# Placement of the first chunk's transposed-row copies on VectorE and ScalarE inside the one-hot lookup loop of a DLRM tower

A Trainium2 kernel in raw Bass, reviewed for correctness before it was run.

## The reference

~~~python
import numpy as np
import jax
import jax.numpy as jnp
def _softmax(x, axis=-1):
    return jax.nn.softmax(x, axis=axis)
def _gelu(x):
    return jax.nn.gelu(x, approximate=True)
def _silu(x):
    return jax.nn.silu(x)
def _sigmoid(x):
    return jax.nn.sigmoid(x)
def _layernorm(x, axis=-1, eps=1e-05):
    m = jnp.mean(x, axis=axis, keepdims=True)
    v = jnp.var(x, axis=axis, keepdims=True)
    return (x - m) / jnp.sqrt(v + eps)
def _scatter_add(tgt, idx, src, axis=0):
    return tgt.at[idx].add(src)
def _segment_sum(src, seg, n):
    return jax.ops.segment_sum(src, seg, n)
kernel_name = 'mk_dlrm_tower_d1_rec_r8_925983'
def setup_inputs(seed: int=0):
    np.random.seed(seed)
    _w = jnp.asarray
    def _rec_inputs():
        import jax
        import jax.numpy as jnp
        _tk = jax.random.key(seed)
        dense_ctx = jax.random.normal(jax.random.fold_in(_tk, 190), (512, 16), jnp.float32)
        ids = jnp.stack([jax.random.randint(jax.random.fold_in(_tk, 200 + f), (512,), 0, v, jnp.int32) for f, v in enumerate([12500, 125000, 12500, 1250, 1250, 1000, 1250, 1000, 1250, 1250, 1250, 12500, 12500, 12500, 12500, 1000, 1000, 1000, 1000, 1250, 1000, 12500, 1250, 1000, 1250, 1000, 1000])], axis=1)
        tbl_0 = 0.05 * jax.random.normal(jax.random.fold_in(_tk, 500 + 0), (12500, 128), jnp.float32)
        tbl_1 = 0.05 * jax.random.normal(jax.random.fold_in(_tk, 500 + 1), (125000, 128), jnp.float32)
        tbl_2 = 0.05 * jax.random.normal(jax.random.fold_in(_tk, 500 + 2), (12500, 128), jnp.float32)
        tbl_3 = 0.05 * jax.random.normal(jax.random.fold_in(_tk, 500 + 3), (1250, 128), jnp.float32)
        tbl_4 = 0.05 * jax.random.normal(jax.random.fold_in(_tk, 500 + 4), (1250, 128), jnp.float32)
        tbl_5 = 0.05 * jax.random.normal(jax.random.fold_in(_tk, 500 + 5), (1000, 128), jnp.float32)
        tbl_6 = 0.05 * jax.random.normal(jax.random.fold_in(_tk, 500 + 6), (1250, 128), jnp.float32)
        tbl_7 = 0.05 * jax.random.normal(jax.random.fold_in(_tk, 500 + 7), (1000, 128), jnp.float32)
        tbl_8 = 0.05 * jax.random.normal(jax.random.fold_in(_tk, 500 + 8), (1250, 128), jnp.float32)
        tbl_9 = 0.05 * jax.random.normal(jax.random.fold_in(_tk, 500 + 9), (1250, 128), jnp.float32)
        tbl_10 = 0.05 * jax.random.normal(jax.random.fold_in(_tk, 500 + 10), (1250, 128), jnp.float32)
        tbl_11 = 0.05 * jax.random.normal(jax.random.fold_in(_tk, 500 + 11), (12500, 128), jnp.float32)
        tbl_12 = 0.05 * jax.random.normal(jax.random.fold_in(_tk, 500 + 12), (12500, 128), jnp.float32)
        tbl_13 = 0.05 * jax.random.normal(jax.random.fold_in(_tk, 500 + 13), (12500, 128), jnp.float32)
        tbl_14 = 0.05 * jax.random.normal(jax.random.fold_in(_tk, 500 + 14), (12500, 128), jnp.float32)
        tbl_15 = 0.05 * jax.random.normal(jax.random.fold_in(_tk, 500 + 15), (1000, 128), jnp.float32)
        tbl_16 = 0.05 * jax.random.normal(jax.random.fold_in(_tk, 500 + 16), (1000, 128), jnp.float32)
        tbl_17 = 0.05 * jax.random.normal(jax.random.fold_in(_tk, 500 + 17), (1000, 128), jnp.float32)
        tbl_18 = 0.05 * jax.random.normal(jax.random.fold_in(_tk, 500 + 18), (1000, 128), jnp.float32)
        tbl_19 = 0.05 * jax.random.normal(jax.random.fold_in(_tk, 500 + 19), (1250, 128), jnp.float32)
        tbl_20 = 0.05 * jax.random.normal(jax.random.fold_in(_tk, 500 + 20), (1000, 128), jnp.float32)
        tbl_21 = 0.05 * jax.random.normal(jax.random.fold_in(_tk, 500 + 21), (12500, 128), jnp.float32)
        tbl_22 = 0.05 * jax.random.normal(jax.random.fold_in(_tk, 500 + 22), (1250, 128), jnp.float32)
        tbl_23 = 0.05 * jax.random.normal(jax.random.fold_in(_tk, 500 + 23), (1000, 128), jnp.float32)
        tbl_24 = 0.05 * jax.random.normal(jax.random.fold_in(_tk, 500 + 24), (1250, 128), jnp.float32)
        tbl_25 = 0.05 * jax.random.normal(jax.random.fold_in(_tk, 500 + 25), (1000, 128), jnp.float32)
        tbl_26 = 0.05 * jax.random.normal(jax.random.fold_in(_tk, 500 + 26), (1000, 128), jnp.float32)
        _rk = jax.random.fold_in(_tk, 7)
        W_top1 = 0.0521996 * jax.random.normal(jax.random.fold_in(_tk, 801), (367, 512), jnp.float32)
        W_top2 = 0.0441942 * jax.random.normal(jax.random.fold_in(_tk, 802), (512, 256), jnp.float32)
        W_top3 = 0.0625 * jax.random.normal(jax.random.fold_in(_tk, 803), (256, 1), jnp.float32)
        b_top1 = jnp.zeros((512,), jnp.float32)
        b_top2 = jnp.zeros((256,), jnp.float32)
        return (dense_ctx, ids, tbl_0, tbl_1, tbl_2, tbl_3, tbl_4, tbl_5, tbl_6, tbl_7, tbl_8, tbl_9, tbl_10, tbl_11, tbl_12, tbl_13, tbl_14, tbl_15, tbl_16, tbl_17, tbl_18, tbl_19, tbl_20, tbl_21, tbl_22, tbl_23, tbl_24, tbl_25, tbl_26, W_top1, b_top1, W_top2, b_top2, W_top3)
    dense_ctx, ids, tbl_0, tbl_1, tbl_2, tbl_3, tbl_4, tbl_5, tbl_6, tbl_7, tbl_8, tbl_9, tbl_10, tbl_11, tbl_12, tbl_13, tbl_14, tbl_15, tbl_16, tbl_17, tbl_18, tbl_19, tbl_20, tbl_21, tbl_22, tbl_23, tbl_24, tbl_25, tbl_26, W_top1, b_top1, W_top2, b_top2, W_top3 = _rec_inputs()
    def _L0_rec_setup():
        import jax, jax.numpy as jnp
        import numpy as np
        def _tri_indices(num_feas):
            return np.array([i * num_feas + j for j in range(1, num_feas) for i in range(j)], dtype=np.int32)
        key = jax.random.key(seed)
        batch, num_feas, embed_dim = (2048, 27, 128)
        inputs = jax.random.normal(key, (batch, num_feas, embed_dim), dtype=jnp.float32)
        return {'inputs': inputs, 'num_feas': num_feas}
    _L0_rec_all = _L0_rec_setup()
    _L0_rec_in = {k: v for k, v in _L0_rec_all.items() if k in ()}
    del _L0_rec_all
    return {'dense_ctx': dense_ctx, 'ids': ids, 'tbl_0': tbl_0, 'tbl_1': tbl_1, 'tbl_2': tbl_2, 'tbl_3': tbl_3, 'tbl_4': tbl_4, 'tbl_5': tbl_5, 'tbl_6': tbl_6, 'tbl_7': tbl_7, 'tbl_8': tbl_8, 'tbl_9': tbl_9, 'tbl_10': tbl_10, 'tbl_11': tbl_11, 'tbl_12': tbl_12, 'tbl_13': tbl_13, 'tbl_14': tbl_14, 'tbl_15': tbl_15, 'tbl_16': tbl_16, 'tbl_17': tbl_17, 'tbl_18': tbl_18, 'tbl_19': tbl_19, 'tbl_20': tbl_20, 'tbl_21': tbl_21, 'tbl_22': tbl_22, 'tbl_23': tbl_23, 'tbl_24': tbl_24, 'tbl_25': tbl_25, 'tbl_26': tbl_26, 'W_top1': W_top1, 'b_top1': b_top1, 'W_top2': W_top2, 'b_top2': b_top2, 'W_top3': W_top3}
def reference(dense_ctx, ids, tbl_0, tbl_1, tbl_2, tbl_3, tbl_4, tbl_5, tbl_6, tbl_7, tbl_8, tbl_9, tbl_10, tbl_11, tbl_12, tbl_13, tbl_14, tbl_15, tbl_16, tbl_17, tbl_18, tbl_19, tbl_20, tbl_21, tbl_22, tbl_23, tbl_24, tbl_25, tbl_26, W_top1, b_top1, W_top2, b_top2, W_top3):
    import jax
    import jax.numpy as jnp
    def _L0_rec_ref(inputs, num_feas):
        import jax, jax.numpy as jnp
        import numpy as np
        def _tri_indices(num_feas):
            return np.array([i * num_feas + j for j in range(1, num_feas) for i in range(j)], dtype=np.int32)
        dot = jnp.einsum('bnd,bmd->bnm', inputs, inputs)
        idx = jnp.asarray(_tri_indices(num_feas))
        flat = dot.reshape(inputs.shape[0], num_feas * num_feas)
        return flat[:, idx]
    e = jnp.stack([tbl_0[ids[:, 0]], tbl_1[ids[:, 1]], tbl_2[ids[:, 2]], tbl_3[ids[:, 3]], tbl_4[ids[:, 4]], tbl_5[ids[:, 5]], tbl_6[ids[:, 6]], tbl_7[ids[:, 7]], tbl_8[ids[:, 8]], tbl_9[ids[:, 9]], tbl_10[ids[:, 10]], tbl_11[ids[:, 11]], tbl_12[ids[:, 12]], tbl_13[ids[:, 13]], tbl_14[ids[:, 14]], tbl_15[ids[:, 15]], tbl_16[ids[:, 16]], tbl_17[ids[:, 17]], tbl_18[ids[:, 18]], tbl_19[ids[:, 19]], tbl_20[ids[:, 20]], tbl_21[ids[:, 21]], tbl_22[ids[:, 22]], tbl_23[ids[:, 23]], tbl_24[ids[:, 24]], tbl_25[ids[:, 25]], tbl_26[ids[:, 26]]], axis=1)
    z = _L0_rec_ref(e, 27)
    z = z.reshape(z.shape[0], -1)
    h = jnp.concatenate([z, dense_ctx], axis=1)
    h = jnp.maximum(h @ W_top1 + b_top1, 0.0)
    h = jnp.maximum(h @ W_top2 + b_top2, 0.0)
    y = h @ W_top3
    return y
_drawn_inputs = setup_inputs
def setup_inputs(seed=0):
    import zlib
    import numpy as np
    out = dict(_drawn_inputs(seed))
    spreads = {'b_top1': (0.0, 0.1), 'b_top2': (0.0, 0.1)}
    factors = {}
    for name, (base, spread) in spreads.items():
        noise = np.random.default_rng([zlib.crc32(name.encode()), seed]).standard_normal(out[name].shape)
        drawn = base * np.exp(spread * noise) if base else spread * noise
        out[name] = jnp.asarray(drawn.astype(out[name].dtype))
    for name, factor in factors.items():
        out[name] = (out[name] * factor).astype(out[name].dtype)
    return out
~~~

## The kernel before

This version deadlocked:

~~~text
DeadlockException: Deadlock detected!
simulate(): machine quiescent with 15 timeline(s) still parked — deadlock:
  core 0 I-103: parked on SemWait { wait: SyncWait { sync_type: semaphore, id: 144, ant_name: Some("acc_read"), wait_mode: sem_ge_imm, wait_value: Some(15), wait_reg: None }, receive_overhead_ns: 0 }
  core 0 I-1434: parked on SemWait { wait: SyncWait { sync_type: semaphore, id: 140, ant_name: Some("act_part"), wait_mode: sem_ge_imm, wait_value: Some(11), wait_reg: None }, receive_overhead_ns: 7 }
  core 0 I-1436: parked on DeviceAcquire { device: Engine { engine: DVE, component: WAIT_STAGE }, role: OTHER, parts: DeviceParts { mask: 65535, mode: 0 } }
  core 0 I-1438: parked on DeviceAcquire { device: Engine { engine: DVE, component: WAIT_STAGE }, role: OTHER, parts: DeviceParts { mask: 65535, mode: 0 } }
  core 0 I-1581: parked on SemWait { wait: SyncWait { sync_type: semaphore, id: 138, ant_name: Some("bcast_done"), wait_mode: sem_ge_imm, wait_value: Some(6), wait_reg: None }, receive_overhead_ns: 4 }
  core 0 I-1703: parked on SemWait { wait: SyncWait { sync_type: semaphore, id: 96, ant_name: Some("barrier_Pool_Activation_PE_DVE_SP_gather"), wait_mode: sem_ge_imm, wait_value: Some(4), wait_reg: None }, receive_overhead_ns: 8 }
  core 0 I-481: parked on DeviceAcquire { device: Engine { engine: PE, component: WAIT_STAGE }, role: OTHER, parts: DeviceParts { mask: 65535, mode: 0 } }
[cut]
~~~

~~~python
from contextlib import ExitStack
import numpy as np
import concourse.bass as bass
from concourse import mybir
F32 = mybir.dt.float32
F16 = mybir.dt.float16
BF16 = mybir.dt.bfloat16
U32 = mybir.dt.uint32
ALU = mybir.AluOpType
ACT = mybir.ActivationFunctionType
P = 128
Q = 32
NQ = P // Q
BANK = 512
ONE_HOT_VOCAB = 1000
MAX_ONE_HOT = 8
VP = 125
VQ = ONE_HOT_VOCAB // VP
FULL_DMA = VP // 16 * 16
def pair_groups(nf, nd):
    groups, j1, extra = [], nf, nd
    while j1 > 1:
        w = j1 - 1
        rows = min((P - extra) // w, j1 - 1)
        groups.append((j1 - rows, j1, w))
        j1 -= rows
        extra = 0
    return groups[::-1]
def runs(features):
    out = []
    for i, f in enumerate(features):
        if out and out[-1][1] + out[-1][2] == f:
            out[-1][2] += 1
        else:
            out.append([i, f, 1])
    return out
def build(nc, dense_ctx, ids, tables, w_top1, b_top1, w_top2, b_top2, w_top3, consts, y):
    B, NF = ids.shape
    D = tables[0].shape[1]
    ND = dense_ctx.shape[1]
    N1, N2 = w_top1.shape[1], w_top2.shape[1]
    M1, M2 = N1 // P, N2 // P
    CH = B // P
    assert D == P and NF <= Q
    one_hot = [f for f in range(NF) if tables[f].shape[0] == ONE_HOT_VOCAB][-MAX_ONE_HOT:]
    gathered = [f for f in range(NF) if f not in one_hot]
    NO, NG = len(one_hot), len(gathered)
    batches = [gathered[i:i + BANK // P] for i in range(0, NG, BANK // P)]
    NB = len(batches)
    groups = pair_groups(NF, ND)
    GP = [(j1 - j0) * w for j0, j1, w in groups]
    GK = GP[:-1] + [GP[-1] + ND]
    spb = Q // 2
    assert spb * NF <= BANK and len(groups) * P <= BANK
    with ExitStack() as ctx:
        def sb(name, shape, dt=F32):
            return ctx.enter_context(nc.sbuf_tensor(name, shape, dt))
        def psum(name, shape):
            return ctx.enter_context(nc.psum_tensor(name, shape, F32))
        def sem(name):
            return ctx.enter_context(nc.semaphore(name))
        cst = sb("cst", [P, P + VQ])
        ident, row_no = cst[:, 0:P], cst[:, P:P + VQ]
        ids_sb = sb("ids_sb", [P, CH, NF], ids.dtype)
        ids_f = sb("ids_f", [P, CH, NF])
        ids_t = sb("ids_t", [NF, B])
        emb = sb("emb", [P, CH, NG, D])
        emb_t = sb("emb_t", [P, B, NF])
        table = sb("table", [P, NO, VQ, D])
        parts = sb("parts", [P, 2, 3, VQ, D], BF16)
        id_row = sb("id_row", [P, 2, B], F16)
        hot = sb("hot", [P, 2, VQ, B], BF16)
        z = sb("z", [P, 2, NF, Q])
        zc = sb("zc", [P, CH, len(groups), P])
        zt = sb("zt", [P, len(groups), B])
        w1 = sb("w1", [P, len(groups), N1])
        w2 = sb("w2", [P, M1, N2])
        w3 = sb("w3", [P, M2])
        b1 = sb("b1", [P, M1])
        b2 = sb("b2", [P, M2])
        h1 = sb("h1", [P, M1, B])
        h2 = sb("h2", [P, M2, B])
        y_row = sb("y_row", [1, B])
        ps_emb = psum("ps_emb", [P, 2, BANK])
        ps_gram = psum("ps_gram", [P, 2, BANK])
        ps_z = psum("ps_z", [P, BANK])
        ps_acc = psum("ps_acc", [P, 2, BANK])
        ids_in = sem("ids_in")
        cst_in = sem("cst_in")
        dense_in = sem("dense_in")
        w_in = sem("w_in")
        table_in = [sem(f"table_in{n}") for n in range(NO)]
        rows_in = [[sem(f"rows_in{c}_{i}") for i in range(NB)] for c in range(CH)]
        y_out = sem("y_out")
        w1_zero = sem("w1_zero")
        init_done = sem("init_done")
        ids_f_ready = sem("ids_f_ready")
        ids_t_done = sem("ids_t_done")
        ids_t_ready = sem("ids_t_ready")
        bcast_done = sem("bcast_done")
        id_row_ready = sem("id_row_ready")
        act_part = sem("act_part")
        dve_part = sem("dve_part")
        hot_ready = sem("hot_ready")
        acc_done = sem("acc_done")
        acc_read = sem("acc_read")
        emb_tr = sem("emb_tr")
        emb_read = [sem("emb_read_dve"), sem("emb_read_act")]
        gram_done = sem("gram_done")
        z_ready = sem("z_ready")
        zc_dve = sem("zc_dve")
        zc_act = sem("zc_act")
        zt_done = sem("zt_done")
        zt_dve = sem("zt_dve")
        zt_act = sem("zt_act")
        ranges = [(0, (CH - 1) * P), ((CH - 1) * P, B)]
        USES = M1 + M2 + 1
        half = (len(groups) + 1) // 2
        def weight_count():
            return 16 * (NF + 4)
        block = ctx.enter_context(nc.Block())
        @block.sync
        def _(sp):
            sp.dma_start(ids_sb[:], ids.rearrange("(c p) f -> p c f", p=P)).then_inc(ids_in, 16)
            for n, f in enumerate(one_hot):
                src = tables[f].rearrange("(p q) d -> p q d", q=VQ)
                for a, b in ((0, FULL_DMA), (FULL_DMA, VP)):
                    sp.dma_start(table[a:b, n], src[a:b]).then_inc(table_in[n], 16)
            sp.dma_start(zc[:, :, len(groups) - 1, GP[-1]:GK[-1]], dense_ctx.rearrange("(c p) e -> p c e", p=P)
                         ).then_inc(dense_in, 16)
            with nc.allow_non_contiguous_dma(reason="biases and last weights, one value per partition"):
                sp.dma_start(b1[:], b_top1.rearrange("(m p) -> p m", p=P)).then_inc(w_in, 16)
                sp.dma_start(b2[:], b_top2.rearrange("(m p) -> p m", p=P)).then_inc(w_in, 16)
                sp.dma_start(w3[:], w_top3.rearrange("(m p) o -> p (m o)", p=P)).then_inc(w_in, 16)
            sp.dma_start(w2[:], w_top2.rearrange("(m p) n -> p m n", p=P)).then_inc(w_in, 16)
            sp.wait_ge(w1_zero, 1)
            for g, (j0, j1, w) in enumerate(groups):
                for j in range(j0, j1):
                    at, first = (j - j0) * w, j * (j - 1) // 2
                    sp.dma_start(w1[at:at + j, g, :], w_top1[first:first + j, :]).then_inc(w_in, 16)
            sp.dma_start(w1[GP[-1]:GK[-1], len(groups) - 1, :], w_top1[NF * (NF - 1) // 2:, :]).then_inc(w_in, 16)
            for r, (b0, bn) in enumerate(ranges):
                sp.wait_ge(acc_read, NO + USES * (r + 1))
                sp.dma_start(y[b0:bn, :].rearrange("b o -> o b"), y_row[0:1, b0:bn]).then_inc(y_out, 16)
            sp.wait_ge(y_out, 16 * len(ranges))
        @block.gpsimd
        def _(pool):
            pool.wait_ge(ids_in, 16)
            for c in range(CH):
                for i, batch in enumerate(batches):
                    for s, f in enumerate(batch):
                        index = ids_sb[:, c, f:f + 1].bitcast(U32)
                        pool.indirect_dma_start(emb[:, c, i * (BANK // P) + s, :], None, tables[f],
                                                bass.IndirectOffsetOnAxis(ap=index, axis=0)
                                                ).then_inc(rows_in[c][i], 16)
        def emb_t_copy(eng_copy, c, i):
            src = ps_emb[:, (c * NB + i) % 2, :].rearrange("p (f b) -> p b f", b=P)
            for at, f, n in runs(batches[i]):
                last = eng_copy(emb_t[:, c * P:(c + 1) * P, f:f + n], src[:, :, at:at + n])
            return last
        def compact(eng_copy, c, g):
            j0, j1, w = groups[g]
            return eng_copy(zc[:, c, g, 0:GP[g]].rearrange("p (j i) -> p j i", i=w), z[:, c % 2, j0:j1, 0:w])
        @block.tensor
        def _(pe):
            def turn_ids():
                pe.wait_ge(cst_in, 16)
                pe.wait_ge(ids_f_ready, 1)
                for c in range(CH):
                    last = pe.transpose(ps_z[0:NF, c * P:(c + 1) * P], ids_f[:, c, :], ident)
                last.then_inc(ids_t_done, 1)
            def broadcast_ids(n):
                pe.wait_ge(ids_t_ready, 1)
                if n:
                    pe.wait_ge(id_row_ready, n)
                f = one_hot[n]
                pe.matmul(ps_z[:, 0:B], ident[0:NF, f:f + 1].to_broadcast([NF, P]), ids_t[:, :],
                          start=True, stop=True).then_inc(bcast_done, 1)
            def look_up(n):
                pe.wait_ge(dve_part, 2 * n + 2)
                pe.wait_ge(hot_ready, n + 1)
                if n >= 2:
                    pe.wait_ge(acc_read, n - 1)
                for q in range(VQ):
                    for part in range(3):
                        last = pe.matmul(ps_acc[:, n % 2, 0:B], parts[0:VP, n % 2, part, q, :], hot[0:VP, n % 2, q, :],
                                         start=(q == 0 and part == 0), stop=(q == VQ - 1 and part == 2))
                last.then_inc(acc_done, 1)
            def turn_rows(c, i):
                t = c * NB + i
                pe.wait_ge(cst_in, 16)
                pe.wait_ge(rows_in[c][i], 16 * len(batches[i]))
                if t >= 2:
                    pe.wait_ge(emb_read[t % 2], t // 2)
                for s in range(len(batches[i])):
                    last = pe.transpose(ps_emb[:, t % 2, s * P:(s + 1) * P], emb[:, c, i * (BANK // P) + s, :], ident)
                last.then_inc(emb_tr, 1)
            def gram(c):
                if c == 0:
                    pe.wait_ge(init_done, 1)
                    pe.wait_ge(acc_read, NO)
                else:
                    pe.wait_ge(z_ready, c)
                done = (c + 1) * NB
                pe.wait_ge(emb_read[0], (done + 1) // 2)
                pe.wait_ge(emb_read[1], done // 2)
                for s in range(Q):
                    for k in range(NQ):
                        e = emb_t[:, c * P + k * Q + s, :]
                        out = ps_gram[k * Q:k * Q + NF, s // spb, s % spb * NF:(s % spb + 1) * NF]
                        last = pe.matmul(out, e, e, start=True, stop=True, tile_position=(0, k * Q))
                last.then_inc(gram_done, 1)
            def turn_products(c):
                pe.wait_ge(zc_dve, c + 1)
                pe.wait_ge(zc_act, c + 1)
                if c == 0:
                    pe.wait_ge(dense_in, 16)
                    pe.wait_ge(id_row_ready, NO)
                else:
                    pe.wait_ge(zt_dve, c)
                    pe.wait_ge(zt_act, c)
                for g in range(len(groups)):
                    last = pe.transpose(ps_z[0:GK[g], g * P:(g + 1) * P], zc[:, c, g, 0:GK[g]], ident)
                last.then_inc(zt_done, 1)
            def dense_layers(r):
                b0, bn = ranges[r]
                n = bn - b0
                u = NO + USES * r
                pe.wait_ge(w_in, weight_count())
                pe.wait_ge(zt_dve, bn // P)
                pe.wait_ge(zt_act, bn // P)
                for m in range(M1):
                    if u >= 2:
                        pe.wait_ge(acc_read, u - 1)
                    for g in range(len(groups)):
                        last = pe.matmul(ps_acc[:, u % 2, 0:n], w1[0:GK[g], g, m * P:(m + 1) * P], zt[0:GK[g], g, b0:bn],
                                         start=(g == 0), stop=(g == len(groups) - 1))
                    last.then_inc(acc_done, 1)
                    u += 1
                for m2 in range(M2):
                    pe.wait_ge(acc_read, u - 1)
                    for m in range(M1):
                        if m2 == 0:
                            pe.wait_ge(acc_read, NO + USES * r + m + 1)
                        last = pe.matmul(ps_acc[:, u % 2, 0:n], w2[:, m, m2 * P:(m2 + 1) * P], h1[:, m, b0:bn],
                                         start=(m == 0), stop=(m == M1 - 1))
                    last.then_inc(acc_done, 1)
                    u += 1
                for m2 in range(M2):
                    pe.wait_ge(acc_read, NO + USES * r + M1 + m2 + 1)
                    last = pe.matmul(ps_acc[0:1, u % 2, 0:n], w3[:, m2:m2 + 1], h2[:, m2, b0:bn],
                                     start=(m2 == 0), stop=(m2 == M2 - 1))
                last.then_inc(acc_done, 1)
            turn_ids()
            if NO:
                broadcast_ids(0)
            for n in range(NO):
                if n + 1 < NO:
                    broadcast_ids(n + 1)
                look_up(n)
                if n == NO // 2 - 1:
                    for i in range(NB):
                        turn_rows(0, i)
            for i in range(NB):
                turn_rows(1, i)
            gram(0)
            gram(1)
            turn_products(0)
            for i in range(NB):
                turn_rows(2, i)
            turn_products(1)
            gram(2)
            turn_products(2)
            dense_layers(0)
            for i in range(NB):
                turn_rows(3, i)
            gram(3)
            turn_products(3)
            dense_layers(1)
        @block.vector
        def _(dve):
            def split(n):
                for a in range(2):
                    dve.wait_ge(act_part, 2 * n + a + 1)
                    if a == 0:
                        out = table[0:VP, n]
                    else:
                        out = parts[0:VP, n % 2, 2]
                    dve.tensor_tensor(out, table[0:VP, n], parts[0:VP, n % 2, a], ALU.subtract).then_inc(dve_part, 1)
            def make_hot(n):
                dve.wait_ge(id_row_ready, n + 1)
                if n == 0:
                    dve.wait_ge(cst_in, 16)
                if n >= 2:
                    dve.wait_ge(acc_done, n - 1)
                for q in range(VQ):
                    last = dve.tensor_scalar(hot[0:VP, n % 2, q, :], id_row[0:VP, n % 2, :], row_no[0:VP, q:q + 1], None,
                                             ALU.is_equal)
                last.then_inc(hot_ready, 1)
            def copy_batches(c):
                for i in range(NB):
                    t = c * NB + i
                    if t % 2 == 0:
                        dve.wait_ge(emb_tr, t + 1)
                        emb_t_copy(dve.tensor_copy, c, i).then_inc(emb_read[0], 1)
            def products(c):
                dve.wait_ge(gram_done, c + 1)
                if c >= 2:
                    dve.wait_ge(zc_act, c - 1)
                src = ps_gram[:, :, 0:spb * NF].rearrange("p h (s j) -> p j h s", j=NF)
                dve.transpose(z[:, c % 2, 1:NF, :], src[:, 1:NF]).then_inc(z_ready, 1)
                dve.wait_ge(z_ready, c + 1)
                for g in range(half):
                    last = compact(dve.tensor_copy, c, g)
                last.then_inc(zc_dve, 1)
            def copy_zt(c):
                dve.wait_ge(zt_done, c + 1)
                for g in range(half):
                    last = dve.tensor_copy(zt[0:GK[g], g, c * P:(c + 1) * P], ps_z[0:GK[g], g * P:(g + 1) * P])
                last.then_inc(zt_dve, 1)
            dve.memset(w1[:], 0.0).then_inc(w1_zero, 1)
            dve.wait_ge(ids_in, 16)
            dve.tensor_copy(ids_f[:], ids_sb[:]).then_inc(ids_f_ready, 1)
            dve.memset(ps_gram[:], 0.0).then_inc(init_done, 1)
            dve.wait_ge(ids_t_done, 1)
            dve.tensor_copy(ids_t[:], ps_z[0:NF, 0:B]).then_inc(ids_t_ready, 1)
            for n in range(NO):
                split(n)
                make_hot(n)
                if n == NO // 2 + 1:
                    copy_batches(0)
            copy_batches(1)
            products(0)
            products(1)
            copy_zt(0)
            copy_batches(2)
            copy_zt(1)
            products(2)
            copy_zt(2)
            copy_batches(3)
            products(3)
            copy_zt(3)
        @block.scalar
        def _(act):
            def copy(out, in_):
                return act.activation(out, in_, ACT.Copy)
            def first_parts(n):
                act.wait_ge(table_in[n], 32)
                if n >= 2:
                    act.wait_ge(acc_done, n - 1)
                copy(parts[0:VP, n % 2, 0], table[0:VP, n]).then_inc(act_part, 1)
                act.wait_ge(dve_part, 2 * n + 1)
                copy(parts[0:VP, n % 2, 1], table[0:VP, n]).then_inc(act_part, 1)
            def copy_id_row(n):
                act.wait_ge(bcast_done, n + 1)
                if n >= 2:
                    act.wait_ge(hot_ready, n - 1)
                copy(id_row[:, n % 2, :], ps_z[:, 0:B]).then_inc(id_row_ready, 1)
            def looked_up(n):
                act.wait_ge(acc_done, n + 1)
                copy(emb_t[:, :, one_hot[n]], ps_acc[:, n % 2, 0:B]).then_inc(acc_read, 1)
            def copy_batches(c):
                for i in range(NB):
                    t = c * NB + i
                    if t % 2 == 1:
                        act.wait_ge(emb_tr, t + 1)
                        emb_t_copy(copy, c, i).then_inc(emb_read[1], 1)
            def compact_products(c):
                act.wait_ge(z_ready, c + 1)
                for g in range(half, len(groups)):
                    last = compact(copy, c, g)
                last.then_inc(zc_act, 1)
            def copy_zt(c):
                act.wait_ge(zt_done, c + 1)
                for g in range(half, len(groups)):
                    last = copy(zt[0:GK[g], g, c * P:(c + 1) * P], ps_z[0:GK[g], g * P:(g + 1) * P])
                last.then_inc(zt_act, 1)
            def dense_layers(r):
                b0, bn = ranges[r]
                n = bn - b0
                u = NO + USES * r
                if r == 0:
                    act.wait_ge(w_in, weight_count())
                for m in range(M1):
                    act.wait_ge(acc_done, u + 1)
                    act.activation(h1[:, m, b0:bn], ps_acc[:, u % 2, 0:n], ACT.Relu,
                                   bias=b1[:, m:m + 1]).then_inc(acc_read, 1)
                    u += 1
                for m2 in range(M2):
                    act.wait_ge(acc_done, u + 1)
                    act.activation(h2[:, m2, b0:bn], ps_acc[:, u % 2, 0:n], ACT.Relu,
                                   bias=b2[:, m2:m2 + 1]).then_inc(acc_read, 1)
                    u += 1
                act.wait_ge(acc_done, u + 1)
                copy(y_row[0:1, b0:bn], ps_acc[0:1, u % 2, 0:n]).then_inc(acc_read, 1)
            act.dma_start(cst[:], consts).then_inc(cst_in, 16)
            if NO:
                first_parts(0)
                copy_id_row(0)
            for n in range(NO):
                if n + 1 < NO:
                    copy_id_row(n + 1)
                    first_parts(n + 1)
                looked_up(n)
                if n == NO // 2:
                    copy_batches(0)
            copy_batches(1)
            compact_products(0)
            compact_products(1)
            copy_zt(0)
            copy_batches(2)
            copy_zt(1)
            compact_products(2)
            copy_zt(2)
            dense_layers(0)
            copy_batches(3)
            compact_products(3)
            copy_zt(3)
            dense_layers(1)
N_TABLES = 27
_INS = ["dense_ctx", "ids"] + [f"tbl_{f}" for f in range(N_TABLES)] + ["W_top1", "b_top1", "W_top2", "b_top2", "W_top3"]
def kernel(**inputs):
    import numpy as _np
    import concourse.bacc as _bacc
    from concourse import mybir as _mybir
    from concourse.bass_utils import run_bass_kernel_spmd as _run
    nc = _bacc.Bacc("TRN2", target_bir_lowering=False, num_devices=1)
    arrays, aps = {}, {}
    def give(name, a):
        arrays[f"in_{name}"] = a
        aps[name] = nc.dram_tensor(f"in_{name}", a.shape, _mybir.dt.from_np(a.dtype), kind="ExternalInput").ap()
    for name in _INS:
        give(name, _np.ascontiguousarray(inputs[name]))
    give("consts", _np.concatenate([_np.eye(P, dtype=_np.float32),
                                    _np.arange(P * VQ, dtype=_np.float32).reshape(P, VQ)], axis=1))
    batch = inputs["ids"].shape[0]
    y = nc.dram_tensor("out_y", (batch, 1), _mybir.dt.float32, kind="ExternalOutput").ap()
    build(nc, aps["dense_ctx"], aps["ids"], [aps[f"tbl_{f}"] for f in range(N_TABLES)], aps["W_top1"], aps["b_top1"],
          aps["W_top2"], aps["b_top2"], aps["W_top3"], aps["consts"], y)
    r = _run(nc, [arrays], core_ids=[0])
    return r.results[0]["out_y"]
~~~

## The change

The kernel looks up eight 1000-row tables by one-hot matmuls and gathers the other nineteen features by indirect DMA. It then forms pairwise dot products per sample and runs three dense layers. TensorE transposes chunk 0's gathered rows halfway through the lookup loop, so that this work overlaps the remaining lookups. The change moves both evacuations of those transposes one iteration earlier: VectorE copies after `make_hot(4)` and ScalarE after `looked_up(3)`. This matches the point after `look_up(3)` where TensorE issues them.

~~~diff
--- before.py
+++ after.py
@@ -326,9 +326,9 @@
             dve.tensor_copy(ids_t[:], ps_z[0:NF, 0:B]).then_inc(ids_t_ready, 1)
             for n in range(NO):
                 split(n)
                 make_hot(n)
-                if n == NO // 2 + 1:
+                if n == NO // 2:
                     copy_batches(0)
             copy_batches(1)
             products(0)
             products(1)
@@ -401,9 +401,9 @@
                 if n + 1 < NO:
                     copy_id_row(n + 1)
                     first_parts(n + 1)
                 looked_up(n)
-                if n == NO // 2:
+                if n == NO // 2 - 1:
                     copy_batches(0)
             copy_batches(1)
             compact_products(0)
             compact_products(1)
~~~

## The check

The check is the build for the chip, then a run in the instruction-level simulator with its race detector on. The run must end, and the outputs must be finite and agree with the reference within bounds. The ways it can end:

A. it passes
B. a data race: two accesses to the same memory (SBUF, PSUM or DRAM) that nothing orders, a PSUM bank conflict among them
C. a semaphore race: a wait that different increments can meet, or an increment or clear that is not ordered with a wait and can change what the wait sees
D. deadlock or hang: instructions wait on each other for ever, whether the build finds the cycle, the simulator stops, or the run times out
E. NaN or inf turns up in an output or on the way
F. wrong values: finite, but they differ from the reference by more than the check allows
G. a read of memory that was never written or still holds another tile's data, or an access out of bounds
H. the build refuses the kernel: no space, an operand or instruction that the hardware rules do not allow, or a check of the builder such as low-precision accumulation
I. the chip stops the program with an error

## The review, before the run

The numbers are NO=8, NG=19, NB=5, CH=4, groups (1,11,10), (11,18,17), (18,23,22), (23,27,26), half=2, USES=7.

**Deadlock around the moved calls (highest risk).** TensorE runs `broadcast_ids(4)`, `look_up(3)`, then `turn_rows(0, 0..4)`, and only then `broadcast_ids(5)`. In the old order, VectorE had to pass `split(5)` before its copies. That needs `first_parts(5)`, which sits behind `copy_id_row(5)` and `bcast_done >= 6`, so the cycle closed.

Now VectorE needs only `split(4)` and `make_hot(4)`.
- `split(4)` needs act_part 9 and 10 from `first_parts(4)`. ScalarE issues that in its n=3 trip, gated by acc_done>=3 and dve_part>=9.
- `make_hot(4)` needs id_row_ready>=5, which follows bcast 5 (issued before `look_up(3)`), and acc_done>=3.

ScalarE needs acc_done>=4 for `looked_up(3)`, which also precedes the transposes. Then t=2 waits emb_read[0]>=1, t=3 waits emb_read[1]>=1 and t=4 waits emb_read[0]>=2. VectorE and ScalarE are both already in their copies, so all three are met. Afterwards `broadcast_ids(5)` needs id_row_ready>=5, already met, and the loop runs on to n=7.

**Rest of the order.**
- t=5 needs emb_read[1]>=2 (t=1,3) and t=6 needs emb_read[0]>=3 (t=0,2,4).
- The gram waits are (3,2), (5,5), (8,7), (10,10), which are exactly the counts of even and odd t.
- `gram(1)` waits z_ready>=1 from `products(0)`, which VectorE reaches after t=6 and t=8.
- `turn_rows(2)` needs VectorE and ScalarE past `copy_zt(0)`, which TensorE has already released.
- `turn_rows(3)` follows `dense_layers(0)` on both TensorE and ScalarE. No cycle is found.

**Counts.** `w_in` gets 4+26+1=31 DMAs, equal to NF+4. `acc_read` ends at 8+14=22, and SP waits 15 and 22. `table_in` gets 32 from two DMAs. `rows_in` is waited at its full total, 64 or 48. Every compute semaphore has a single incrementing engine, so no wait can be met by mixed increments.

**ps_emb.** Bank t%2 is rewritten after `emb_read[t % 2] >= t // 2`. VectorE reads only even banks and ScalarE only odd ones.

**ps_acc.** Use u waits acc_read>=u-1, which releases use u-2. The last layer's wait of 13 covers bank reuse as well as h2[0].

**ps_gram.** It is zeroed before `init_done`, so partitions 27–31 of each quadrant are written when the transpose reads them. Reuse waits on `z_ready`.

**parts, hot, id_row.** Reuse is held by acc_done>=n-1 or hot_ready>=n-1. The in-place `table` subtraction and its second read are ordered through ScalarE's wait on `dve_part`.

**emb_t.** VectorE and ScalarE write disjoint feature columns concurrently. `gram(0)` waits both emb_read semaphores and acc_read>=8.

**z.** ScalarE's reads are released by `zc_act`. VectorE's own reads are ordered by `dve.wait_ge(z_ready, c + 1)` and, transitively, by zt_done.

**Least trusted: `copy_zt`.** VectorE and ScalarE both wait on zt_done and read different columns of the single bank `ps_z` at once. The Trainium skill's PSUM page says that even two reads by different engines collide on silicon. The check is a simulator race detector. Two reads hold no data hazard, and TensorE's rewrite waits for both `zt_dve` and `zt_act`. A detector that counts read against read as a bank conflict would report it here.

**Layout and uninitialised reads.** `runs` gives (12–14),(19) and (21–22),(24) for the last batches, and only written columns of ps_emb are read. `zc` is read to GK, with 104..120 from `dense_in`. The zeroed `w1` rows cancel the unwanted i>=j products.

**Numerics.** Ids below 1000 are exact in fp16. Three bf16 parts rebuild an fp32 row in fp32 PSUM. The pair order j(j-1)/2+i matches the reference.

**Build.** The previous version reached the simulator with the same tensors and instructions, so a refusal is unlikely.

Chances: A 79%, B 11%, C 2%, D 3%, E 1%, F 2%, G 1%, H 0.5%, I 0.5%.

Forecast: A.

## The result

The version failed with a data race.

~~~text
PsumBankConflict: PSUM bank conflict (core 0): Activation READ(ps_z) and the earlier DVE READ(ps_z) both use PSUM bank 4, partitions 0-31, and nothing orders them: the earlier instruction is DVE instruction #99 and engine Activation is only synchronized with DVE instructions through #95. Two engines may not access one 2048-byte PSUM bank within the same 32-partition quadrant at the same time, reads included and whether or not their bytes overlap (here partitions 0-118 on DVE and 0-109 on Activation): the bank is one single-ported RAM per partition and the hardware does not arbitrate. On trn2 the NEFF runs to completion and NRT reports TRAINIUM_NC_ERROR_TYPE_PSUM_COLLISION (NRT_EXEC_COMPLETED_WITH_ERR, code 1004), a colliding read can return corrupted data and a colliding Activation or DVE write is mostly dropped; measured for every pairing of a PE write, an Activation read or write and a DVE read or write in one block, clean across quadrants and across banks. Order the two with a semaphore wait, or put them on different banks. (neuron-cc's scheduler fences such pairs, in a pass concourse does not run; Tile serializes the accesses to each PSUM bank.)
Prior Instruction I-1499 : DVE TensorCopy out=[dt.float32@zt_set+512:[[2048, 119], [1, 128]]] in=[dt.float32@ps_z_set+128:[[512, 119], [1, 128]]]  update:S[zt_dve]++1
Current Instruction I-1631 : ACT Activation wait:S[zt_done]>=1 out=[dt.float32@zt_set+1024:[[2048, 110], [1, 128]]] in=[dt.float32@ps_z_set+256:[[512, 110], [1, 128]], 0, 1, 0] func=ActivationFunctionType.Copy 
~~~

## The repair

A later version passed the same check. Against the failing version:

~~~diff
--- before.py
+++ after.py
@@ -111,8 +111,7 @@
         zc_dve = sem("zc_dve")
         zc_act = sem("zc_act")
         zt_done = sem("zt_done")
-        zt_dve = sem("zt_dve")
-        zt_act = sem("zt_act")
+        zt_ready = sem("zt_ready")
         ranges = [(0, (CH - 1) * P), ((CH - 1) * P, B)]
         USES = M1 + M2 + 1
         half = (len(groups) + 1) // 2
@@ -165,6 +164,7 @@
         def _(pe):
             def turn_ids():
                 pe.wait_ge(cst_in, 16)
+                pe.wait_ge(init_done, 1)
                 pe.wait_ge(ids_f_ready, 1)
                 for c in range(CH):
                     last = pe.transpose(ps_z[0:NF, c * P:(c + 1) * P], ids_f[:, c, :], ident)
@@ -197,7 +197,7 @@
                 last.then_inc(emb_tr, 1)
             def gram(c):
                 if c == 0:
-                    pe.wait_ge(init_done, 1)
+                    pe.wait_ge(init_done, 2)
                     pe.wait_ge(acc_read, NO)
                 else:
                     pe.wait_ge(z_ready, c)
@@ -217,8 +217,7 @@
                     pe.wait_ge(dense_in, 16)
                     pe.wait_ge(id_row_ready, NO)
                 else:
-                    pe.wait_ge(zt_dve, c)
-                    pe.wait_ge(zt_act, c)
+                    pe.wait_ge(zt_ready, c)
                 for g in range(len(groups)):
                     last = pe.transpose(ps_z[0:GK[g], g * P:(g + 1) * P], zc[:, c, g, 0:GK[g]], ident)
                 last.then_inc(zt_done, 1)
@@ -227,8 +226,7 @@
                 n = bn - b0
                 u = NO + USES * r
                 pe.wait_ge(w_in, weight_count())
-                pe.wait_ge(zt_dve, bn // P)
-                pe.wait_ge(zt_act, bn // P)
+                pe.wait_ge(zt_ready, bn // P)
                 for m in range(M1):
                     if u >= 2:
                         pe.wait_ge(acc_read, u - 1)
@@ -315,10 +313,11 @@
                 last.then_inc(zc_dve, 1)
             def copy_zt(c):
                 dve.wait_ge(zt_done, c + 1)
-                for g in range(half):
-                    last = dve.tensor_copy(zt[0:GK[g], g, c * P:(c + 1) * P], ps_z[0:GK[g], g * P:(g + 1) * P])
-                last.then_inc(zt_dve, 1)
+                rows = max(GK)
+                dve.tensor_copy(zt[0:rows, :, c * P:(c + 1) * P],
+                                ps_z[0:rows, :].rearrange("p (g b) -> p g b", b=P)).then_inc(zt_ready, 1)
             dve.memset(w1[:], 0.0).then_inc(w1_zero, 1)
+            dve.memset(ps_z[:], 0.0).then_inc(init_done, 1)
             dve.wait_ge(ids_in, 16)
             dve.tensor_copy(ids_f[:], ids_sb[:]).then_inc(ids_f_ready, 1)
             dve.memset(ps_gram[:], 0.0).then_inc(init_done, 1)
@@ -370,11 +369,6 @@
                 for g in range(half, len(groups)):
                     last = compact(copy, c, g)
                 last.then_inc(zc_act, 1)
-            def copy_zt(c):
-                act.wait_ge(zt_done, c + 1)
-                for g in range(half, len(groups)):
-                    last = copy(zt[0:GK[g], g, c * P:(c + 1) * P], ps_z[0:GK[g], g * P:(g + 1) * P])
-                last.then_inc(zt_act, 1)
             def dense_layers(r):
                 b0, bn = ranges[r]
                 n = bn - b0
@@ -407,15 +401,11 @@
             copy_batches(1)
             compact_products(0)
             compact_products(1)
-            copy_zt(0)
             copy_batches(2)
-            copy_zt(1)
             compact_products(2)
-            copy_zt(2)
             dense_layers(0)
             copy_batches(3)
             compact_products(3)
-            copy_zt(3)
             dense_layers(1)
 N_TABLES = 27
 _INS = ["dense_ctx", "ids"] + [f"tbl_{f}" for f in range(N_TABLES)] + ["W_top1", "b_top1", "W_top2", "b_top2", "W_top3"]
~~~

## Which parts matter

Each of these was run through the same check:

- only the part of the repair at lines 168 to 200 (from `pe.wait_ge(ids_f_ready, 1)`) of the failing version: deadlocked ("DeadlockException: Deadlock detected! / simulate(): machine quiescent with 29 timeline(s) still parked — deadlock: /   core 0 I-103: parked on SemWait { wait: SyncWait { sync_type: semaphore, id: 144, ant_name: Some("acc_read"), wait_mode: sem_ge_imm, wait_value: Some(15), wait_reg: None }, receive_overhead_ns: 0 }")
- only the part of the repair at lines 410 to 418 (from `copy_zt(0)`) of the failing version: deadlocked ("DeadlockException: Deadlock detected! / simulate(): machine quiescent with 17 timeline(s) still parked — deadlock: /   core 0 I-103: parked on SemWait { wait: SyncWait { sync_type: semaphore, id: 144, ant_name: Some("acc_read"), wait_mode: sem_ge_imm, wait_value: Some(15), wait_reg: None }, receive_overhead_ns: 0 }")
- the repair without its part at lines 168 to 200 (from `pe.wait_ge(ids_f_ready, 1)`) of the failing version: passed the check

## Why

The fault is in `copy_zt`, which the change did not touch. TensorE transposes four groups of 128 columns into `ps_z`, declared `psum("ps_z", [P, BANK])`: 512 fp32 columns, exactly one 2 KiB bank. With `half` equal to 2, VectorE copies groups 0 and 1 out and ScalarE copies groups 2 and 3. Both wait only on `wait_ge(zt_done, c + 1)`, so one increment releases both. The columns differ, but the bank and the partitions from 0 upward are the same.

The message fits chunk 0. GK is 100, 119, 110, 120. The VectorE read at `ps_z_set+128` over 119 partitions is group 1, and the ScalarE read at `ps_z_set+256` over 110 partitions is group 2, waiting on `S[zt_done]>=1`.

The instruction numbers also count out. VectorE issues 4 set-up instructions, 8 × (2 + 8) = 80 in the lookup loop, 4 in `copy_batches(0)` and 3 in `copy_batches(1)`, which makes 91. `products(0)` is #92–94. `products(1)` is its transpose #95 and two compactions #96–97. `copy_zt(0)` is #98–99. ScalarE's newest knowledge of VectorE is `z_ready >= 2` from `compact_products(1)`, which is #95. The path through `zt_done` reaches only `zc_dve >= 1`, which is #94. Nothing covers #98 or #99. TensorE's waits on `zt_dve` and `zt_act` protect the next rewrite of the bank and do not order the two readers.

The split was already in the version before, whose run deadlocked. Moving the two `copy_batches(0)` calls let the run get as far as this pair.

The repair removes ScalarE's `copy_zt` and its four calls. VectorE copies all groups in one `tensor_copy`, and `zt_dve` and `zt_act` become `zt_ready`. After `turn_products` only one engine reads `ps_z`, and TensorE's rewrite waits on `zt_ready`. This is a cure, because the overlapping access no longer exists.

The runs of parts agree:
- Removing only the ScalarE calls deadlocks. No conflict was reported, but `zt_act` then has no increment. In TensorE's code `turn_products(0)` comes first, and `turn_products(1)` then waits for `zt_act >= 1` for ever. `acc_read` stays short of SP's 15. The calls and the waits must change together.
- The two `init_done` lines alone deadlock. VectorE's only increment is the `ps_gram` memset near its start, while TensorE's later `gram(0)` now asks for 2.
- The repair without those two lines passes, so they have nothing to do with the fault. `turn_ids` already waits on `ids_f_ready`, which follows the new `ps_z` memset on VectorE. `gram(0)` already waits on `emb_read[0]`, which follows the `ps_gram` memset.

The wider copy reads rows 0 to 119 in every group, beyond rows that some transposes write. By reading, `broadcast_ids` has already written `ps_z[:, 0:B]` on all partitions, and the dense layers read only `zt[0:GK[g], ...]`. The `ps_z` memset therefore looks unnecessary here; removing it was not run.

A smaller repair would keep the split and put `act.wait_ge(zt_dve, c + 1)` at the start of ScalarE's `copy_zt` (not run).

The evidence does not settle whether the two reads overlapped, or whether the failing version holds another fault after this one.

## On a chip

Yes, if the two reads overlap, which nothing prevents, since one increment of `zt_done` releases both. The Trainium skill's page "PSUM — Partial Sum Buffer" reports that a ScalarE read beside a VectorE read on one bank and quadrant raises `PSUM_COLLISION` (status 1004) and mostly returns wrong data, even at disjoint columns; the tool message names the same error and says that a colliding read can return corrupted data. No chip run of this kernel is shown.

## The review in hindsight

The review named the cause and chose another letter. Its least-trusted place was `copy_zt`, with the right two readers, the single bank `ps_z` and the rule that two reads by different engines collide on silicon.

The step that went wrong is "The check is a simulator race detector. Two reads hold no data hazard, and TensorE's rewrite waits for both `zt_dve` and `zt_act`." It favoured a detector that judges only data hazards, although its last sentence there allowed for one that counts two reads as a bank conflict, and it gave B 11%. Case B is worded with "a PSUM bank conflict among them", so the bank rule was part of what is checked.

The second half of that sentence answers a different question. Those waits protect the bank from TensorE's next write and put no order between VectorE and ScalarE.

The code settled the matter before any run. `len(groups) * P <= BANK` puts all four groups in one bank, both `copy_zt` functions wait only on `zt_done`, and neither waits on the other's semaphore. The review had applied the right test to `ps_emb`: "VectorE reads only even banks and ScalarE only odd ones". The same test on `ps_z` fails.

Its deadlock trace was sound. The run passed the moved calls and reached chunk 0's `copy_zt`.

## What to carry to other kernels

For every PSUM bank, list all engines that touch it, readers included, and find what orders each pair of accesses by different engines to the same 32-partition quadrant; disjoint columns and a shared "producer done" wait do not order two readers. When evacuation is split between VectorE and ScalarE, give each its own bank or its own 32-partition quadrants, or make one wait for the other. When a change cures a deadlock, review the code past the old stopping point as if it were new, because the earlier run says nothing about it. If a reader is removed, remove or replace the waits on its semaphore in the same edit, after checking what else those waits ordered.
